# A change to a kernel

A Trainium2 kernel in Tile for eight cores. Each change is traced through the code before it is run; then its result is given, and at the end why.

## The inputs

From the reference program:

~~~python
kernel_name = 'mk_prb_d1_jaxref_r8_cccf64'
~~~

The reference program's inputs, by name, type and shape, before any split over the cores:

~~~text
L0_attn_h: bfloat16 [4, 512, 256]
L0_attn_w_q_a: bfloat16 [256, 192]
L0_attn_g_q_a: bfloat16 [192]
L0_attn_w_q_b: bfloat16 [192, 3072]
L0_attn_w_kv_a: bfloat16 [256, 128]
L0_attn_g_kv_a: bfloat16 [64]
L0_attn_w_kv_b: bfloat16 [64, 4096]
L0_attn_w_o: bfloat16 [2048, 256]
L0_ffn_router_w: bfloat16 [64, 256]
L0_ffn_w_gate: bfloat16 [64, 256, 96]
L0_ffn_w_up: bfloat16 [64, 256, 96]
L0_ffn_w_down: bfloat16 [64, 96, 256]
~~~

## The kernel

This version passes the check below.

~~~python
import numpy as np
import ml_dtypes
from concourse import mybir
import concourse.bass as bass
BF = mybir.dt.bfloat16
F32 = mybir.dt.float32
ALU = mybir.AluOpType
AF = mybir.ActivationFunctionType
AX = mybir.AxisListType
G8 = [list(range(8))]
ALL = ("core_a", "core_b", "hbm")
SCALE = 1.0 / float(np.sqrt(192.0))
def input_shard_spec():
    return {
        "L0_attn_h": (("core_a", "core_b"), None, None),
        "L0_attn_w_q_b": (None, ALL),
        "L0_attn_w_kv_b": (None, ALL),
        "L0_attn_w_o": (ALL, None),
        "L0_ffn_w_gate": (ALL, None, None),
        "L0_ffn_w_up": (ALL, None, None),
        "L0_ffn_w_down": (ALL, None, None),
    }
def _tables():
    bf = ml_dtypes.bfloat16
    p = np.arange(128)
    ident = np.eye(128)
    ones = np.ones((128, 128))
    strict = (p[:, None] < p[None, :]).astype(np.float64)
    iota1 = np.broadcast_to((np.arange(64) + 1)[None, :, None], (128, 64, 2)).reshape(128, 128)
    scan = np.broadcast_to((np.arange(8) > 0)[None, None, :], (128, 8, 8)).reshape(128, 64)
    e2 = np.concatenate([np.eye(64), np.eye(64)], 0)
    dsel = np.zeros((128, 4, 8))
    for c in range(4):
        dsel[0::2, c, 2 * c] = 1
        dsel[1::2, c, 2 * c + 1] = 1
    inv = 1.0 / 10000.0 ** (np.arange(0, 64, 2) / 64.0)
    def cs(pos):
        f = pos[..., None] * inv
        c = np.concatenate([np.cos(f), np.cos(f)], -1)
        s = np.concatenate([-np.sin(f), np.sin(f)], -1)
        return c, s
    kc, ks = cs((np.arange(4)[None, :] * 128 + p[:, None]).astype(np.float64))
    stat = np.concatenate(
        [ident, strict, iota1, scan, e2, dsel.reshape(128, 32), kc[..., 0:32].reshape(128, 128), ks.reshape(128, 256)], 1
    )
    dyn = []
    for h in range(2):
        pos = (np.arange(2)[:, None] * 256 + 2 * p[None, :] + h).reshape(256).astype(np.float64)
        c, s = cs(pos)
        r = np.arange(64)
        neg = np.where(p[None, :] > 2 * r[:, None] + h, -1e30, 0.0)
        dyn.append(np.concatenate([np.concatenate([c.T, c.T], 0), np.concatenate([s.T, s.T], 0), np.concatenate([neg, neg], 0)], 1))
    return stat.astype(bf), np.stack(dyn, 1).astype(bf)
ORDER = "a" + "mm" + "a" + "mm" + "ama" + "am" + "am" + "am" + "am" + "am" + "amm" + "am" + "am" + "mm" + "amamma" + "aaaa" + "1aaaam0"
def kernel(tc, ins, outs):
    nc = tc.nc
    from contextlib import ExitStack
    ET = mybir.EngineType
    with ExitStack() as es:
        es.enter_context(tc.manual_schedule(engines={ET.PE, ET.Activation, ET.DVE}))
        _Kernel(tc, ins, outs, es).run()
class _Kernel:
    def __init__(self, tc, ins, outs, es):
        self.tc, self.nc, self.ins, self.out, self.es = tc, tc.nc, ins, outs[0], es
        stat_np, dyn_np = _tables()
        self.stat_d = self.nc.inline_tensor(stat_np, name="cst_stat")
        self.dyn_d = self.nc.inline_tensor(dyn_np, name="cst_dyn")
        self.nstat = stat_np.shape[1]
        self.pool = es.enter_context(tc.sbuf_pool(name="sb", bufs=1))
        self.dpool = es.enter_context(tc.sbuf_pool(name="dp", bufs=1))
        self.t1p = es.enter_context(tc.sbuf_pool(name="t1p", bufs=2))
        self.ppool = es.enter_context(tc.sbuf_pool(name="pt", bufs=6))
        self.wk = es.enter_context(tc.psum_pool(name="wk", bufs=2))
        self.sp = es.enter_context(tc.psum_pool(name="sp", bufs=3))
        self.op = es.enter_context(tc.psum_pool(name="op", bufs=1))
    def W(self, dt=F32):
        return self.wk.tile([128, 512 if dt == F32 else 1024], dt, name="w", tag="w")
    def S(self, dt=F32):
        return self.sp.tile([128, 512 if dt == F32 else 1024], dt, name="s", tag="s")
    def O(self, i, dt=F32):
        return self.op.tile([128, 512 if dt == F32 else 1024], dt, name=f"o{i}", tag=f"o{i}")
    def T(self, shape, dt=BF, name=None):
        return self.pool.tile(shape, dt, name=name)
    def gather(self, dst, src, stream):
        with self.tc.collective(replica_groups=G8, shared_outs=[dst], sems=1, stream=stream) as cc:
            (s0,) = cc.sems
            n = cc.remote_dma_broadcast_einops(dst, src, remote_sem=s0, repeat="R p f -> S p R f")
            cc.wait_inc(s0, n, acquire=[dst])
    def a2a(self, dst, src, stream):
        with self.tc.collective(replica_groups=G8, shared_outs=[dst], sems=1, stream=stream) as cc:
            (s0,) = cc.sems
            n = cc.remote_dma_broadcast_einops(dst, src, remote_sem=s0, rearrange="R p S f -> S p R f")
            cc.wait_inc(s0, n, acquire=[dst])
    def run(self):
        self.fin = self.T([128, 2, 256], BF, "fin")
        self.every = self.T([128, 2, 8, 256], BF, "every")
        self.ax = self.T([128, 2, 256], F32, "ax")
        self.front()
        a = self.attention()
        m = self.moe()
        for who in ORDER:
            if who in "01":
                self.final(int(who))
            else:
                next({"a": a, "m": m}[who], None)
    def warm(self, n):
        for _ in range(n):
            self.nc.tensor.matmul(self.dm[:], self.ones[:], self.warmr[:], start=True, stop=True)
    def front(self):
        nc, T, ins = self.nc, self.T, self.ins
        x = ins["L0_attn_h"]
        wqb = ins["L0_attn_w_q_b"]
        pev = wqb[:, :].rearrange("r (i d) -> r i d", i=2)
        cst = T([128, self.nstat], BF, "cst")
        xb = T([128, 4, 256], BF, "xb")
        self.xo = xo = T([128, 2, 256], BF, "xo")
        wq0 = T([128, 384], BF, "wq0")
        wq1 = T([64, 384], BF, "wq1")
        wkv = T([64, 512], BF, "wkv")
        wo = T([128, 2, 256], BF, "wo")
        pay = T([128, 384], BF, "pay")
        rt = T([64, 256], BF, "rt")
        wqa = T([128, 2, 192], BF, "wqa")
        wkva = T([128, 2, 128], BF, "wkva")
        gq = T([128, 192], BF, "gq")
        gk = T([128, 64], BF, "gk")
        dyn = T([128, 640], BF, "dyn")
        self.wg = wg = T([128, 4, 4, 96], BF, "wg")
        self.wu = wu = T([128, 4, 4, 96], BF, "wu")
        self.wd = wd = T([96, 8, 256], BF, "wd")
        hs = nc.scalar.partition_id() % 2
        nc.sync.dma_start(out=cst[:, 0:128], in_=self.stat_d[:, 0:128])
        nc.scalar.dma_start(
            out=xo[:].unsqueeze(2),
            in_=x[0, :, :].rearrange("(j p h) f -> p j h f", j=2, h=2)[:, :, bass.ds(hs, 1), :],
        )
        nc.sync.dma_start(out=rt[:], in_=ins["L0_ffn_router_w"][:, :])
        nc.sync.dma_start(out=wq0[:], in_=wqb[0:128, :])
        nc.sync.dma_start(out=wq1[:], in_=wqb[128:192, :])
        nc.sync.dma_start(out=wkv[:], in_=ins["L0_attn_w_kv_b"][:, :])
        nc.sync.dma_start(out=xb[:], in_=x[0, :, :].rearrange("(t p) f -> p t f", p=128))
        nc.sync.dma_start(out=wqa[:], in_=ins["L0_attn_w_q_a"][:, :].rearrange("(c p) o -> p c o", c=2))
        nc.sync.dma_start(out=pay[:, 128:256].rearrange("p (i d) -> p i d", i=2), in_=pev[0:128, :, 128:192])
        nc.sync.dma_start(out=pay[64:128, 256:384].rearrange("p (i d) -> p i d", i=2), in_=pev[128:192, :, 128:192])
        nc.sync.dma_start(out=wkva[:], in_=ins["L0_attn_w_kv_a"][:, :].rearrange("(c p) o -> p c o", c=2))
        nc.sync.dma_start(out=cst[:, 128:], in_=self.stat_d[:, 128:])
        nc.sync.dma_start(out=gq[:], in_=ins["L0_attn_g_q_a"][:].unsqueeze(0).to_broadcast([128, 192]))
        nc.sync.dma_start(out=gk[:], in_=ins["L0_attn_g_kv_a"][:].unsqueeze(0).to_broadcast([128, 64]))
        nc.sync.dma_start(out=wo[:], in_=ins["L0_attn_w_o"][:, :].rearrange("(i p) o -> p i o", i=2))
        o = 0
        def cut(n):
            nonlocal o
            o += n
            return cst[:, o - n : o]
        ident, strict, iota1, scan, e2, dsel, kcos, ksin = (cut(n) for n in (128, 128, 128, 64, 64, 32, 128, 256))
        self.ident, self.strict, self.iota1, self.scan, self.e2, self.dsel = ident, strict, iota1, scan, e2, dsel
        self.qcos, self.qsin, self.neg = dyn[:, 0:256], dyn[:, 256:512], dyn[:, 512:640]
        self.warmr = T([128, 512], BF, "warmr")
        self.ones = ones = T([128, 128], BF, "ones")
        nc.vector.memset(ones[:], 1.0)
        nc.vector.memset(self.warmr[:], 1.0)
        nh = T([128, 8], F32, "nh")
        nc.gpsimd.memset(nh[:], -0.5)
        self.kk = kk = T([128, 4, 130], BF, "kk")
        nc.gpsimd.memset(kk[:, :, 128:129], 1.0)
        self.hm = T([96, 2, 4, 64, 2], BF, "hm")
        self.zs = T([128, 8, 8], BF, "zs")
        self.part = T([128, 2, 8, 256], BF, "part")
        nc.gpsimd.memset(self.zs[:], 0.0)
        nc.gpsimd.memset(self.hm[:], 0.0)
        for j in range(2):
            nc.gpsimd.memset(self.part[:, j, 4:8, :], 0.0)
        self.dm = self.O(2)
        self.warm(8)
        st = T([128, 6, 6], F32, "st")
        mv = T([128, 6, 2], F32, "mv")
        nm = T([128, 6], F32, "nm")
        ve = T([128, 6], F32, "ve")
        rs = T([128, 6], F32, "rs")
        nmr = T([128, 2], F32, "nmr")
        xc = T([128, 6, 256], BF, "xc")
        ve6 = T([128, 6], F32, "ve6")
        rr = T([128, 6], F32, "rr")
        m6 = T([128, 6], F32, "m6")
        ms = T([128, 8], F32, "ms")
        sq = T([128, 192], BF, "sq")
        pr = self.O(0, BF)
        for c in range(2):
            nc.tensor.transpose(pr[:, c * 64 : c * 64 + 64], rt[:, c * 128 : c * 128 + 128], ident[0:64, 0:64])
        wrT = T([128, 2, 64], BF, "wrT")
        nc.scalar.copy(wrT[:], pr[:, 0:128].rearrange("p (c n) -> p c n", c=2))
        pto = self.S(BF)
        for j in range(2):
            for c in range(2):
                nc.tensor.transpose(pto[:, c * 256 + j * 128 : c * 256 + j * 128 + 128], xo[:, j, c * 128 : c * 128 + 128], ident)
        xoT = T([128, 2, 256], BF, "xoT")
        nc.scalar.copy(xoT[:], pto[:, 0:512].rearrange("p (c n) -> p c n", c=2))
        for j in range(2):
            nc.vector.bn_stats(st[:, j, :], xo[:, j, :])
        for j in range(2):
            nc.vector.bn_aggr(mv[:, j, :], st[:, j, :])
        nc.vector.tensor_scalar_add(ve[:, 0:2], mv[:, 0:2, 1], 1e-5)
        nc.gpsimd.tensor_tensor(rs[:, 0:2], ve[:, 0:2], nh[:, 0:2], op=ALU.pow)
        nc.vector.tensor_scalar_mul(nm[:, 0:2], mv[:, 0:2, 0], -1.0)
        for j in range(2):
            nc.vector.tensor_scalar(xc[:, j, :], xo[:, j, :], mv[:, j, 0:1], None, op0=ALU.subtract)
        nc.vector.tensor_scalar_mul(ve6[:, 0:2], ve[:, 0:2], 1e-6)
        plg = self.O(1)
        for c in range(2):
            nc.tensor.matmul(plg[:, 256:320], ones[:], wrT[:, c, :], start=(c == 0), stop=(c == 1))
        pt = self.W(BF)
        for i in range(2):
            nc.tensor.transpose(pt[:, i * 192 : i * 192 + 128], wq0[:, i * 192 : i * 192 + 128], ident)
            nc.tensor.transpose(pt[:, i * 192 + 128 : i * 192 + 192], wq1[:, i * 192 : i * 192 + 128], ident[0:64, 0:64])
        self.warm(2)
        wsb = T([128, 64], F32, "wsb")
        nc.vector.tensor_copy(wsb[:], plg[:, 256:320])
        for j in range(2):
            for c in range(2):
                nc.tensor.matmul(plg[:, j * 64 : j * 64 + 64], xoT[:, c, j * 128 : j * 128 + 128], wrT[:, c, :], start=(c == 0), stop=(c == 1))
        ptc = self.S(BF)
        for j in range(2):
            for c in range(2):
                nc.tensor.transpose(ptc[:, c * 256 + j * 128 : c * 256 + j * 128 + 128], xc[:, j, c * 128 : c * 128 + 128], ident)
        for i in range(2):
            nc.tensor.transpose(pt[:, 384 + i * 64 : 448 + i * 64], wkv[:, i * 256 : i * 256 + 128], ident[0:64, 0:64])
            nc.tensor.transpose(pt[:, 512 + i * 64 : 576 + i * 64], wkv[:, i * 256 + 128 : i * 256 + 256], ident[0:64, 0:64])
        wT = T([128, 640], BF, "wT")
        self.xns = xns = T([128, 2, 4, 64], BF, "xns")
        lg = T([128, 2, 64], F32, "lg")
        mx = T([128, 2, 8], F32, "mx")
        Ms = T([128, 8, 2, 8], BF, "Ms")
        nb = T([128, 2], F32, "nb")
        ex = T([128, 2, 64], F32, "ex")
        em = T([128, 2, 64], F32, "em")
        Z = T([128, 2], F32, "Z")
        s8 = T([128, 2], F32, "s8")
        den = T([128, 2], F32, "den")
        rden = T([128, 2], F32, "rden")
        Ws = T([128, 8, 2, 8], BF, "Ws")
        qn = T([128, 2, 256], BF, "qn")
        nc.scalar.copy(wT[:], pt[:, 0:640])
        for j in range(2):
            nc.vector.scalar_tensor_tensor(lg[:, j, :], wsb[:], nm[:, j : j + 1], plg[:, j * 64 : j * 64 + 64], op0=ALU.mult, op1=ALU.add)
        nc.vector.tensor_tensor(nmr[:], nm[:, 0:2], rs[:, 0:2], op=ALU.mult)
        for j in range(2):
            nc.scalar.activation(xns[:, j], xo[:, j, :].rearrange("p (q c) -> p c q", c=4), AF.Identity, bias=nmr[:, j : j + 1], scale=rs[:, j : j + 1])
        for j in range(2):
            nc.vector.max(mx[:, j, :], lg[:, j, :])
        for j in range(2):
            nc.vector.tensor_scalar(Ms[:, :, j, :], lg[:, j, :].rearrange("p (s e) -> p s e", s=8), mx[:, j, 7:8], None, op0=ALU.is_ge)
        self.Mr = Mr = T([128, 8, 16], BF, "Mr")
        self.a2a(Mr[:], Ms[:].rearrange("p s j e -> p s (j e)"), "c")
        self.xall = xall = T([128, 8, 512], BF, "xall")
        self.gather(xall[:], xns[:].rearrange("p j c q -> p (j c q)"), "a")
        xcoT = T([128, 2, 256], BF, "xcoT")
        nc.vector.tensor_copy(xcoT[:], ptc[:, 0:512].rearrange("p (c n) -> p c n", c=2))
        nc.vector.scalar_tensor_tensor(nb[:], mx[:, :, 0], -1.0, rs[:, 0:2], op0=ALU.mult, op1=ALU.mult)
        for j in range(2):
            nc.scalar.activation(ex[:, j, :], lg[:, j, :], AF.Exp, bias=nb[:, j : j + 1], scale=rs[:, j : j + 1], accum_out=Z[:, j : j + 1])
        self.warm(4)
        pm = self.W()
        for i in range(2):
            wuk = wT[:, 384 + i * 64 : 448 + i * 64]
            nc.tensor.matmul(pm[:, i * 64 : i * 64 + 64], wT[:, i * 192 : i * 192 + 128], wuk, start=True, stop=True)
            nc.tensor.matmul(pm[0:64, 128 + i * 64 : 192 + i * 64], wT[:, i * 192 + 128 : i * 192 + 192], wuk, start=True, stop=True)
        nc.vector.tensor_copy(pay[:, 0:128], pm[:, 0:128])
        nc.vector.tensor_copy(pay[0:64, 256:384], pm[0:64, 128:256])
        self.wall = wall = T([128, 8, 384], BF, "wall")
        self.wvo = wvo = T([128, 8, 256], BF, "wvo")
        self.gather(wall[:], pay[:], "b")
        for hf in range(2):
            pa = slice(64 * hf, 64 * hf + 64)
            es_ = slice(4 * hf, 4 * hf + 4)
            for w_, nme in ((wg, "L0_ffn_w_gate"), (wu, "L0_ffn_w_up")):
                nc.gpsimd.tensor_copy(w_[64 * hf : 64 * hf + 1, 0, 0, 0:1], pay[64 * hf : 64 * hf + 1, 0:1])
                nc.sync.dma_start(out=w_[pa].rearrange("p e c f -> p e (c f)"), in_=ins[nme][es_, :, :].rearrange("e (p c) f -> p e (c f)", c=4))
        nc.gpsimd.tensor_copy(wd[0:1, 0, 0:1], pay[0:1, 256:257])
        nc.sync.dma_start(out=wd[:], in_=ins["L0_ffn_w_down"][:, :, :].rearrange("e f o -> f e o"))
        nc.scalar.dma_start(out=dyn[:].unsqueeze(1), in_=self.dyn_d[:, bass.ds(hs, 1), :])
        pq = self.S()
        for j in range(2):
            for c in range(2):
                nc.tensor.matmul(pq[:, j * 192 : j * 192 + 192], xcoT[:, c, j * 128 : j * 128 + 128], wqa[:, c, :], start=(c == 0), stop=(c == 1))
        for j in range(2):
            nc.scalar.activation(sq[:], pq[:, j * 192 : j * 192 + 192], AF.Square, accum_out=ms[:, j : j + 1])
        pm2 = self.O(0)
        for i in range(2):
            nc.tensor.matmul(pm2[i * 64 : i * 64 + 64, 0:256], wT[:, 512 + i * 64 : 576 + i * 64], wo[:, i, :], start=True, stop=True)
        self.warm(7)
        for t in range(2, 6):
            nc.vector.bn_stats(st[:, t, :], xb[:, t - 2, :])
        for t in range(2, 6):
            nc.vector.bn_aggr(mv[:, t, :], st[:, t, :])
        nc.vector.tensor_scalar_mul(nm[:, 2:6], mv[:, 2:6, 0], -1.0)
        nc.vector.tensor_scalar_add(ve[:, 2:6], mv[:, 2:6, 1], 1e-5)
        nc.gpsimd.tensor_tensor(rs[:, 2:6], ve[:, 2:6], nh[:, 2:6], op=ALU.pow)
        self.slots_a()
        self.slots_b()
        self.warm(2)
        nc.vector.scalar_tensor_tensor(m6[:, 0:2], ms[:, 0:2], 1.0 / 192, ve6[:, 0:2], op0=ALU.mult, op1=ALU.add)
        nc.gpsimd.tensor_tensor(rr[:, 0:2], m6[:, 0:2], nh[:, 0:2], op=ALU.pow)
        nc.vector.tensor_scalar_mul(ve6[:, 2:6], ve[:, 2:6], 1e-6)
        self.slots_c()
        self.build_D(0, 3)
        for j in range(2):
            nc.vector.scalar_tensor_tensor(qn[:, j, 0:192], pq[:, j * 192 : j * 192 + 192], rr[:, j : j + 1], gq[:], op0=ALU.mult, op1=ALU.mult)
        nc.vector.tensor_copy(qn[:, :, 192:256], qn[:, :, 128:192])
        self.build_D(3, 5)
        for j in range(2):
            nc.vector.scalar_tensor_tensor(
                em[:, j, :].rearrange("p (s e) -> p s e", s=8),
                ex[:, j, :].rearrange("p (s e) -> p s e", s=8),
                1.0,
                Ms[:, :, j, :],
                op0=ALU.mult,
                op1=ALU.mult,
                accum_out=s8[:, j : j + 1],
            )
        nc.vector.scalar_tensor_tensor(den[:], Z[:], 1e-20, s8[:], op0=ALU.mult, op1=ALU.add)
        nc.vector.reciprocal(rden[:], den[:])
        for j in range(2):
            nc.vector.tensor_scalar(Ws[:, :, j, :], em[:, j, :].rearrange("p (s e) -> p s e", s=8), rden[:, j : j + 1], None, op0=ALU.mult)
        self.build_D(5, 8)
        self.Wr = Wr = T([128, 8, 16], BF, "Wr")
        self.a2a(Wr[:], Ws[:].rearrange("p s j e -> p s (j e)"), "c")
        ptb = self.W(BF)
        xcT = T([128, 2, 512], BF, "xcT")
        for t in range(2, 6):
            nc.scalar.activation(xc[:, t, :], xb[:, t - 2, :], AF.Identity, bias=nm[:, t : t + 1])
        for t in range(4):
            for c in range(2):
                nc.tensor.transpose(ptb[:, c * 512 + t * 128 : c * 512 + t * 128 + 128], xc[:, 2 + t, c * 128 : c * 128 + 128], ident)
        self.qT = qT = T([128, 2, 256], BF, "qT")
        for c in range(2):
            nc.scalar.copy(xcT[:, c], ptb[:, c * 512 : c * 512 + 512])
        pkv = self.O(1)
        for t in range(4):
            for c in range(2):
                nc.tensor.matmul(pkv[:, t * 128 : t * 128 + 128], xcT[:, c, t * 128 : t * 128 + 128], wkva[:, c, :], start=(c == 0), stop=(c == 1))
        pqt = self.S(BF)
        for j in range(2):
            for c in range(2):
                nc.tensor.transpose(pqt[:, c * 256 + j * 128 : c * 256 + j * 128 + 128], qn[:, j, c * 128 : c * 128 + 128], ident)
        self.warm(5)
        pkv3 = pkv[:].rearrange("p (t d) -> p t d", t=4)
        for t in range(4):
            nc.scalar.activation(sq[:, 0:64], pkv3[:, t, 0:64], AF.Square, accum_out=ms[:, 2 + t : 3 + t])
        kp = T([128, 4, 64], F32, "kp")
        k1 = T([128, 4, 64], F32, "k1")
        k2 = T([128, 4, 64], F32, "k2")
        nc.scalar.copy(qT[:], pqt[:, 0:512].rearrange("p (c n) -> p c n", c=2))
        for t in range(4):
            nc.scalar.activation(kp[:, t, :], pkv3[:, t, 64:128], AF.Copy, scale=rs[:, 2 + t : 3 + t])
        pvo = T([128, 256], BF, "pvo")
        nc.scalar.copy(pvo[:], pm2[:, 0:256])
        self.gather(wvo[:], pvo[:], "b")
        nc.vector.scalar_tensor_tensor(m6[:, 2:6], ms[:, 2:6], 1.0 / 64, ve6[:, 2:6], op0=ALU.mult, op1=ALU.add)
        nc.gpsimd.tensor_tensor(rr[:, 2:6], m6[:, 2:6], nh[:, 2:6], op=ALU.pow)
        self.psw = psw = T([128, 8, 2, 2, 64], BF, "psw")
        for s, src, cp in ((0, wall[:, :, 128:256], nc.vector.tensor_copy), (1, wall[:, :, 256:384], nc.vector.tensor_copy)):
            lo = 64 * s
            v = src[lo:128].rearrange("p r (i t f) -> p r i t f", i=2, t=2)
            dst = psw[lo:128, :, s].rearrange("p r i (t f) -> p r i t f", t=2)
            for t in range(2):
                cp(dst[:, :, :, t, :], v[:, :, :, 1 - t, :])
        kc3 = kcos.rearrange("p (t d) -> p t d", t=4).unsqueeze(2).to_broadcast([128, 4, 2, 32])
        ks3 = ksin.rearrange("p (t d) -> p t d", t=4)
        nc.vector.tensor_tensor(k1[:].rearrange("p t (a d) -> p t a d", a=2), kp[:].rearrange("p t (a d) -> p t a d", a=2), kc3, op=ALU.mult)
        nc.vector.tensor_tensor(k2[:, :, 0:32], kp[:, :, 32:64], ks3[:, :, 0:32], op=ALU.mult)
        nc.vector.tensor_tensor(k2[:, :, 32:64], kp[:, :, 0:32], ks3[:, :, 32:64], op=ALU.mult)
        for t in range(4):
            nc.vector.scalar_tensor_tensor(kk[:, t, 64:128], pkv3[:, t, 0:64], rr[:, 2 + t : 3 + t], gk[:], op0=ALU.mult, op1=ALU.mult)
        nc.vector.tensor_tensor(kk[:, :, 0:64], k1[:], k2[:], op=ALU.add)
        self.kT = T([128, 2, 512], BF, "kT")
    def keys_T(self):
        nc, kk, kT = self.nc, self.kk, self.kT
        pkt = self.O(2, BF)
        for a in (1, 0):
            for t in range(4):
                for hf in range(2):
                    nc.tensor.transpose(pkt[64 * hf : 64 * hf + 64, a * 512 + t * 128 : a * 512 + t * 128 + 128], kk[:, t, a * 64 : a * 64 + 64], self.ident)
        nc.scalar.copy(kT[:, 0], pkt[:, 0:512])
        nc.vector.tensor_copy(kT[:, 1], pkt[:, 512:1024])
    def slots_a(self):
        nc, T, Mr = self.nc, self.T, self.Mr
        M5 = Mr[:].rearrange("p (b h) (j e) -> p b h j e", h=2, j=2)
        S2 = T([128, 4, 2, 8], BF, "S2")
        pre = T([128, 64], BF, "pre")
        nc.vector.tensor_tensor(S2[:], M5[:, :, 0], M5[:, :, 1], op=ALU.add)
        nc.vector.tensor_copy(self.zs[:, :, 1:8], S2[:].rearrange("p b j e -> p e (b j)")[:, :, 0:7])
        nc.vector.tensor_tensor_scan(pre[:], self.scan, self.zs[:].rearrange("p e k -> p (e k)"), 0.0, op0=ALU.mult, op1=ALU.add)
        self.S2, self.pre = S2, pre
    def slots_b(self):
        nc, S2, pre = self.nc, self.S2, self.pre
        self.pc = pc = self.W()
        nc.tensor.matmul(pc[:, 0:64], self.strict, S2[:].rearrange("p b j e -> p (b j e)"), start=True, stop=False)
        nc.tensor.matmul(pc[:, 0:64], self.ones[:], pre[:].rearrange("p (e k) -> p k e", e=8), start=False, stop=True)
    def slots_c(self):
        nc, T, Mr = self.nc, self.T, self.Mr
        cnt = T([128, 4, 2, 16], F32, "cnt")
        Pp = T([128, 4, 2, 16], BF, "Pp")
        M4 = Mr[:].rearrange("p (b h) f -> p b h f", h=2)
        pc3 = self.pc[:, 0:64].rearrange("p (b f) -> p b f", b=4)
        nc.vector.tensor_copy(cnt[:, :, 0, :], pc3)
        nc.vector.tensor_tensor(cnt[:, :, 1, :], pc3, M4[:, :, 0], op=ALU.add)
        nc.vector.scalar_tensor_tensor(
            Pp[:].rearrange("p b h f -> p (b h f)"),
            cnt[:].rearrange("p b h f -> p (b h f)"),
            1.0,
            Mr[:].rearrange("p r f -> p (r f)"),
            op0=ALU.add,
            op1=ALU.mult,
        )
        self.Pv = Pp[:].rearrange("p b h (j e) -> p (b h) j e", j=2)
        self.D = {}
        self.tiles = [(2 * b + h, j) for b in range(2) for j in range(2) for h in range(2)]
    def build_D(self, a, b):
        io3 = self.iota1.rearrange("p (s e) -> p s e", e=2).unsqueeze(1).to_broadcast([128, 4, 64, 2])
        for r, j in self.tiles[a:b]:
            d = self.dpool.tile([128, 4, 64, 2], BF, name=f"D{r}_{j}")
            pv = self.Pv[:, r, j, :].rearrange("p (c e) -> p c e", e=2).unsqueeze(2).to_broadcast([128, 4, 64, 2])
            self.nc.vector.tensor_tensor(d[:], io3, pv, op=ALU.is_equal)
            self.D[r, j] = d
    def moe(self):
        nc, T, D, tiles = self.nc, self.T, self.D, self.tiles
        nt = len(tiles)
        pg = [self.W(), self.W()]
        for n_, (r, j) in enumerate(tiles):
            for c in range(4):
                for hf in range(2):
                    nc.tensor.matmul(
                        pg[c // 2][64 * hf : 64 * hf + 64, (c % 2) * 256 : (c % 2) * 256 + 256],
                        self.xall[:, r, j * 256 + c * 64 : j * 256 + c * 64 + 64],
                        D[r, j][:].rearrange("p c s e -> p (c s e)")[:, hf * 256 : hf * 256 + 256],
                        start=(n_ == 0 and c % 2 == 0),
                        stop=(n_ == nt - 1),
                        skip_group_check=True,
                    )
            if n_ % 2:
                yield
        xbT = T([128, 4, 256], BF, "xbT")
        for h in range(2):
            nc.scalar.copy(xbT[:, 2 * h : 2 * h + 2, :], pg[h][:].rearrange("p (c n) -> p c n", c=2))
        pw = self.W()
        for c in range(4):
            for n_, (r, j) in enumerate(tiles):
                nc.tensor.matmul(
                    pw[:, c * 8 : c * 8 + 8],
                    D[r, j][:, c].rearrange("p s e -> p (s e)"),
                    self.Wr[:, r, j * 8 : j * 8 + 8],
                    start=(n_ == 0),
                    stop=(n_ == nt - 1),
                )
        ws0 = T([128, 32], F32, "ws0")
        wsl = T([128, 4], F32, "wsl")
        nc.vector.tensor_tensor(ws0[:], pw[:, 0:32], self.dsel, op=ALU.mult)
        nc.vector.reduce_sum(wsl[:], ws0[:].rearrange("p (c e) -> p c e", c=4), axis=AX.X)
        yield
        xbv = xbT[:].rearrange("p k (c s e) -> p k c e s", c=2, e=2)
        pgu = [self.W(), self.W()]
        for e in range(4):
            for k, w_ in enumerate((self.wg, self.wu)):
                for c in range(4):
                    for hf in range(2):
                        pa = slice(64 * hf, 64 * hf + 64)
                        nc.tensor.matmul(
                            pgu[hf][0:96, k * 256 + e * 64 : k * 256 + e * 64 + 64],
                            w_[pa, e, c, :],
                            xbv[pa, c, e // 2, e % 2, :],
                            start=(c == 0),
                            stop=(c == 3),
                        )
            if e == 1:
                yield
        th = T([96, 2, 256], F32, "th")
        ga = T([96, 2, 256], F32, "ga")
        hm = self.hm
        for hf in range(2):
            nc.scalar.activation(th[:, hf, :], pgu[hf][0:96, 0:256], AF.Tanh, scale=0.5)
        for hf in range(2):
            nc.vector.scalar_tensor_tensor(ga[:, hf, :], th[:, hf, :], 1.0, pgu[hf][0:96, 0:256], op0=ALU.add, op1=ALU.mult)
            gav = ga[:, hf, :].rearrange("p (c e s) -> p c e s", c=2, e=2)
            puv = pgu[hf][0:96, 256:512].rearrange("p (c e s) -> p c e s", c=2, e=2)
            for el in range(2):
                nc.vector.scalar_tensor_tensor(hm[:, el, 2 * hf : 2 * hf + 2, :, el], gav[:, :, el], 0.5, puv[:, :, el], op0=ALU.mult, op1=ALU.mult)
        yield
        DT = T([128, 4, nt, 128], BF, "DT")
        def dt(c):
            pd = self.W(BF)
            for q, (r, j) in enumerate(tiles):
                nc.tensor.transpose(pd[:, q * 128 : q * 128 + 128], D[r, j][:, c].rearrange("p s e -> p (s e)"), self.ident)
            nc.vector.tensor_copy(DT[:, c].rearrange("p q n -> p (q n)"), pd[:])
        dt(0)
        yield
        dt(1)
        yield
        yb = T([128, 4, 256], BF, "yb")
        for c2 in range(2):
            py = self.W()
            for c1 in range(2):
                for i in range(2):
                    c = 2 * c2 + c1
                    nc.tensor.matmul(py[:, c1 * 256 : c1 * 256 + 256], hm[:, i, c].rearrange("p s e -> p (s e)"), self.wd[:, 2 * c + i, :], start=(i == 0), stop=(i == 1))
            for c1 in range(2):
                c = 2 * c2 + c1
                if c1:
                    nc.scalar.activation(yb[:, c, :], py[:, c1 * 256 : c1 * 256 + 256], AF.Copy, scale=wsl[:, c : c + 1])
                else:
                    nc.vector.tensor_scalar(yb[:, c, :], py[:, c1 * 256 : c1 * 256 + 256], wsl[:, c : c + 1], None, op0=ALU.mult)
        yield
        dt(2)
        yield
        dt(3)
        yield
        self.moe_ = moe = T([128, 2, 256], BF, "moe")
        for j in (1, 0):
            for r2 in range(2):
                pp = self.W()
                for r1 in range(2):
                    r = 2 * r2 + r1
                    for c in range(4):
                        nc.tensor.matmul(pp[:, r1 * 256 : r1 * 256 + 256], DT[:, c, tiles.index((r, j)), :], yb[:, c, :], start=(c == 0), stop=(c == 3))
                nc.vector.tensor_copy(self.part[:, j, 2 * r2 : 2 * r2 + 2, :].rearrange("p r f -> p (r f)"), pp[:])
                yield
            with self.tc.collective(replica_groups=G8, shared_outs=[moe[:, j, :]], shared_ins=[self.part[:, j]], sems=1, stream="ca"[j]) as cc:
                (s0,) = cc.sems
                n = cc.remote_dma_broadcast_einops(moe[:, j, :], self.part[:, j], remote_sem=s0, reduce="R p S f -> S p f", op=ALU.add)
                cc.wait_inc(s0, n, acquire=[moe[:, j, :]], acquire_for_writing=[self.part[:, j]])
            yield
    def queries(self):
        nc, T, wall, qT, t1p, psw = self.nc, self.T, self.wall, self.qT, self.t1p, self.psw
        self.X = X = T([128, 8, 256], BF, "X")
        self.Y = Y = T([128, 8, 256], BF, "Y")
        qc2 = self.qcos.unsqueeze(1).to_broadcast([128, 2, 256])
        qs2 = self.qsin.unsqueeze(1).to_broadcast([128, 2, 256])
        for g in range(4):
            P1, PA, P2 = (self.O(0), self.O(1), self.O(2)) if g % 2 else (self.S(), self.S(), self.S())
            for i in range(2):
                r = 2 * g + i
                cs_ = slice(i * 256, i * 256 + 256)
                nc.tensor.matmul(P1[:, cs_], wall[:, r, 128:256], qT[:, 0, :], start=True, stop=False)
                nc.tensor.matmul(PA[:, cs_], wall[:, r, 0:128], qT[:, 0, :], start=True, stop=False)
                nc.tensor.matmul(P1[:, cs_], wall[64:128, r, 256:384], qT[64:128, 1, :], start=False, stop=True)
                nc.tensor.matmul(PA[:, cs_], wall[0:64, r, 256:384], qT[0:64, 1, :], start=False, stop=True)
            for i in range(2):
                r = 2 * g + i
                cs_ = slice(i * 256, i * 256 + 256)
                nc.tensor.matmul(P2[:, cs_], psw[:, r, 0].rearrange("p i f -> p (i f)"), qT[:, 0, :], start=True, stop=False)
                nc.tensor.matmul(P2[:, cs_], psw[64:128, r, 1].rearrange("p i f -> p (i f)"), qT[64:128, 1, :], start=False, stop=True)
            if g == 0:
                self.keys_T()
            t1 = t1p.tile([128, 2, 256], BF, name="t1")
            t2 = t1p.tile([128, 2, 256], BF, name="t2")
            Xg = X[:, 2 * g : 2 * g + 2, :]
            nc.vector.tensor_tensor(t1[:], P1[:].rearrange("p (i n) -> p i n", i=2), qc2, op=ALU.mult)
            nc.scalar.copy(Y[:, 2 * g : 2 * g + 2, :], PA[:].rearrange("p (i n) -> p i n", i=2))
            if g < 2:
                nc.vector.tensor_tensor(t2[:], P2[:].rearrange("p (i n) -> p i n", i=2), qs2, op=ALU.mult)
            else:
                tb = t1p.tile([128, 2, 256], BF, name="tb")
                nc.scalar.copy(tb[:], P2[:].rearrange("p (i n) -> p i n", i=2))
                nc.vector.tensor_tensor(t2[:], tb[:], qs2, op=ALU.mult)
            nc.vector.tensor_tensor(Xg, t1[:], t2[:], op=ALU.add)
            yield
    def attention(self):
        nc, T, X, kT, kk = self.nc, self.T, None, self.kT, self.kk
        yield from self.queries()
        X, Y = self.X, self.Y
        neg, e2 = self.neg, self.e2
        def home(hd):
            return (hd // 8, hd % 8) if hd % 8 < 7 else (2, hd // 8)
        pend = None
        for j in (1, 0):
            O = [self.O(i) for i in range(3)]
            fresh = [True] * 3
            units = [(0, 128, None), (1, 128, None), (2, 128, 0), (3, 64, 0)] if j else [(0, 128, 0), (1, 64, 0)]
            rl = T([128, 16], F32, f"rl{j}")
            on = T([128, 16, 64], BF, f"on{j}")
            oT = T([128, 8, 128], BF, f"oT{j}")
            def pv(un, kt, nq, ck, Ps):
                for hf in range(2):
                    for a in range(4):
                        bk, sl = home(2 * (ck * 4 + a) + hf)
                        dst = O[bk][:, sl * 65 : sl * 65 + 65]
                        nc.tensor.matmul(
                            dst if nq == 128 else dst[64:128],
                            Ps[hf][:, a * nq : a * nq + nq],
                            kk[:, kt, 64:129],
                            start=fresh[bk],
                            stop=un == len(units) - 1,
                            skip_group_check=True,
                        )
                        fresh[bk] = False
                if un < len(units) - 1:
                    return
                for bk, n, sl, h0 in ((ck, 7, 0, 8 * ck), (2, 1, ck, 8 * ck + 7)):
                    ov = O[bk][:, sl * 65 : (sl + n) * 65].rearrange("p (a d) -> p a d", d=65)
                    nc.vector.reciprocal(rl[:, h0 : h0 + n], ov[:, :, 64])
                    nc.vector.tensor_tensor(on[:, h0 : h0 + n, :], ov[:, :, 0:64], rl[:, h0 : h0 + n].unsqueeze(2).to_broadcast([128, n, 64]), op=ALU.mult)
            def outp(ck):
                pot = self.W(BF)
                for r in range(4):
                    nc.tensor.transpose(pot[:, r * 128 : r * 128 + 128], on[:, 8 * ck + 2 * r : 8 * ck + 2 * r + 2, :].rearrange("p a d -> p (a d)"), self.ident)
                nc.vector.tensor_copy(oT[:, 4 * ck : 4 * ck + 4].rearrange("p r n -> p (r n)"), pot[:, 0:512])
            last = None
            for ck in range(2):
                pr_ = slice(ck * 4, ck * 4 + 4)
                for un, (kt, nq, dg) in enumerate(units):
                    ps = [self.S(), self.S()]
                    q0 = j * 128 + (128 - nq)
                    svs = [ps[hf][:, 0 : 4 * nq].rearrange("p (a n) -> p a n", a=4) for hf in range(2)]
                    pas = [slice(64 * hf, 64 * hf + 64) for hf in range(2)]
                    ksl = slice(kt * 128, kt * 128 + 128)
                    for hf in range(2):
                        nc.tensor.matmul(svs[hf], kT[pas[hf], 0, ksl], X[pas[hf], pr_, q0 : q0 + nq], start=True, stop=False)
                    if dg is not None:
                        for hf in range(2):
                            nc.tensor.matmul(svs[hf][:, :, 0:64], neg[pas[hf], :], e2[pas[hf], :].unsqueeze(1).to_broadcast([64, 4, 64]), start=False, stop=False)
                    for hf in range(2):
                        nc.tensor.matmul(svs[hf], kT[pas[hf], 1, ksl], Y[pas[hf], pr_, q0 : q0 + nq], start=False, stop=True)
                    Ps = []
                    for hf in range(2):
                        P = self.ppool.tile([128, 512], BF, name="P")
                        nc.scalar.activation(P[:, 0 : 4 * nq], ps[hf][:, 0 : 4 * nq], AF.Exp, scale=SCALE)
                        Ps.append(P)
                    if pend is not None:
                        pend()
                    pend = lambda a=(un, kt, nq, ck, Ps), f=pv: f(*a)
                    yield
                    if last is not None and un == 1:
                        last()
                        last = None
                last = lambda ck=ck, f=outp: f(ck)
            pend()
            pend = None
            last()
            yield
            pf = self.W()
            for r in range(8):
                nc.tensor.matmul(pf[:, 0:256], oT[:, r, :], self.wvo[:, r, :], start=(r == 0), stop=(r == 7))
            nc.vector.tensor_tensor(self.ax[:, j, :], pf[:, 0:256], self.xo[:, j, :], op=ALU.add)
            yield
    def final(self, j):
        nc = self.nc
        nc.vector.tensor_tensor(self.fin[:, j, :], self.ax[:, j, :], self.moe_[:, j, :], op=ALU.add)
        self.gather(self.every[:, j], self.fin[:, j, :], "b")
        ov = self.out[:, :, :].rearrange("b (j p h) f -> j p b h f", j=2, h=2)
        nc.sync.dma_start(out=ov[j], in_=self.every[:, j].rearrange("p (b h) f -> p b h f", h=2))
~~~

## The check

Each version is built for the chip and then run in the instruction-level simulator with its race detector on. The run must end, and the outputs must be finite and agree with the reference within bounds. A version can fail by a data race, a semaphore race, a deadlock, NaN or inf, wrong values, a read of memory that it has not written, or a refusal by the build. The simulator fills memory that was never written with NaN and refuses most reads of bytes that still belong to an earlier tile. Tile gives a tile its slot at its first write; tiles of one tag take their slots in the order in which the code first writes them, while other ready work may be reordered; a deadlock over slots is found when the kernel is built.

## Change 1, to the kernel above

~~~diff
--- before.py
+++ after.py
@@ -51,7 +51,7 @@
         neg = np.where(p[None, :] > 2 * r[:, None] + h, -1e30, 0.0)
         dyn.append(np.concatenate([np.concatenate([c.T, c.T], 0), np.concatenate([s.T, s.T], 0), np.concatenate([neg, neg], 0)], 1))
     return stat.astype(bf), np.stack(dyn, 1).astype(bf)
-ORDER = "a" + "mm" + "a" + "mm" + "ama" + "am" + "am" + "am" + "am" + "am" + "amm" + "am" + "am" + "mm" + "amamma" + "aaaa" + "1aaaam0"
+ORDER = "mm" + "a" + "mm" + "a" + "m" + "aa" + "a" + "mamamamamamamma" + "m" + "a" + "m" + "amam" + "aaam" + "1" + "a" + "0"
 def kernel(tc, ins, outs):
     nc = tc.nc
     from contextlib import ExitStack
@@ -331,7 +331,7 @@
         for t in range(4):
             for c in range(2):
                 nc.tensor.transpose(ptb[:, c * 512 + t * 128 : c * 512 + t * 128 + 128], xc[:, 2 + t, c * 128 : c * 128 + 128], ident)
-        self.qT = qT = T([128, 2, 256], BF, "qT")
+        self.qT = qT = T([128, 3, 256], BF, "qT")
         for c in range(2):
             nc.scalar.copy(xcT[:, c], ptb[:, c * 512 : c * 512 + 512])
         pkv = self.O(1)
@@ -342,14 +342,17 @@
         for j in range(2):
             for c in range(2):
                 nc.tensor.transpose(pqt[:, c * 256 + j * 128 : c * 256 + j * 128 + 128], qn[:, j, c * 128 : c * 128 + 128], ident)
-        self.warm(5)
         pkv3 = pkv[:].rearrange("p (t d) -> p t d", t=4)
         for t in range(4):
             nc.scalar.activation(sq[:, 0:64], pkv3[:, t, 0:64], AF.Square, accum_out=ms[:, 2 + t : 3 + t])
         kp = T([128, 4, 64], F32, "kp")
         k1 = T([128, 4, 64], F32, "k1")
         k2 = T([128, 4, 64], F32, "k2")
-        nc.scalar.copy(qT[:], pqt[:, 0:512].rearrange("p (c n) -> p c n", c=2))
+        nc.gpsimd.memset(qT[64:128, 1, :], 0.0)
+        nc.gpsimd.memset(qT[0:64, 2, :], 0.0)
+        nc.scalar.copy(qT[:, 0, :], pqt[:, 0:256])
+        nc.scalar.copy(qT[0:64, 1, :], pqt[0:64, 256:512])
+        nc.scalar.copy(qT[64:128, 2, :], pqt[64:128, 256:512])
         for t in range(4):
             nc.scalar.activation(kp[:, t, :], pkv3[:, t, 64:128], AF.Copy, scale=rs[:, 2 + t : 3 + t])
         pvo = T([128, 256], BF, "pvo")
@@ -358,6 +361,7 @@
         nc.vector.scalar_tensor_tensor(m6[:, 2:6], ms[:, 2:6], 1.0 / 64, ve6[:, 2:6], op0=ALU.mult, op1=ALU.add)
         nc.gpsimd.tensor_tensor(rr[:, 2:6], m6[:, 2:6], nh[:, 2:6], op=ALU.pow)
         self.psw = psw = T([128, 8, 2, 2, 64], BF, "psw")
+        nc.gpsimd.memset(psw[0:64, :, 1], 0.0)
         for s, src, cp in ((0, wall[:, :, 128:256], nc.vector.tensor_copy), (1, wall[:, :, 256:384], nc.vector.tensor_copy)):
             lo = 64 * s
             v = src[lo:128].rearrange("p r (i t f) -> p r i t f", i=2, t=2)
@@ -541,13 +545,13 @@
                 cs_ = slice(i * 256, i * 256 + 256)
                 nc.tensor.matmul(P1[:, cs_], wall[:, r, 128:256], qT[:, 0, :], start=True, stop=False)
                 nc.tensor.matmul(PA[:, cs_], wall[:, r, 0:128], qT[:, 0, :], start=True, stop=False)
-                nc.tensor.matmul(P1[:, cs_], wall[64:128, r, 256:384], qT[64:128, 1, :], start=False, stop=True)
-                nc.tensor.matmul(PA[:, cs_], wall[0:64, r, 256:384], qT[0:64, 1, :], start=False, stop=True)
+                nc.tensor.matmul(P1[:, cs_], wall[:, r, 256:384], qT[:, 2, :], start=False, stop=True)
+                nc.tensor.matmul(PA[:, cs_], wall[:, r, 256:384], qT[:, 1, :], start=False, stop=True)
             for i in range(2):
                 r = 2 * g + i
                 cs_ = slice(i * 256, i * 256 + 256)
                 nc.tensor.matmul(P2[:, cs_], psw[:, r, 0].rearrange("p i f -> p (i f)"), qT[:, 0, :], start=True, stop=False)
-                nc.tensor.matmul(P2[:, cs_], psw[64:128, r, 1].rearrange("p i f -> p (i f)"), qT[64:128, 1, :], start=False, stop=True)
+                nc.tensor.matmul(P2[:, cs_], psw[:, r, 1].rearrange("p i f -> p (i f)"), qT[:, 2, :], start=False, stop=True)
             if g == 0:
                 self.keys_T()
             t1 = t1p.tile([128, 2, 256], BF, name="t1")
~~~

### Trace

1. The diff, hunk by hunk.
- `ORDER` is a new string of `a`, `m`, `1`, `0` steps. It sets the program order on PE, Activation and DVE, and with it the `w`, `s`, `o0`..`o2` slots.
- `qT` grows from `[128, 2, 256]` to `[128, 3, 256]`, 512 more bytes per partition.
- `self.warm(5)`, five matmuls into `self.dm` (tag `o2`), goes.
- One ACT copy into `qT` becomes three, with two GpSimd memsets for the empty halves.
- A GpSimd memset fills `psw[0:64, :, 1]`.
- In `queries`, three 64-row matmuls per head pair become 128-row ones, with planes 1 and 2 of `qT`.

2. Who writes each byte of `qT`? Plane 0 comes from `pqt[:, 0:256]`. Plane 1 rows 0-63 come from `pqt[0:64, 256:512]` and rows 64-127 from a memset. Plane 2 rows 0-63 come from a memset and rows 64-127 from `pqt[64:128, 256:512]`. All three planes are covered. `pqt` is `[128, 1024]` in BF, and both halves of its c=1 columns are written from `qn[:, j, 128:256]`. Columns 192:256 of `qn` duplicate 128:192, as `nc.vector.tensor_copy(qn[:, :, 192:256], qn[:, :, 128:192])` shows.

3. Are the wider stationary operands written and finite? `wall[:, r, 256:384]` comes from `pay[:, 256:384]`. Rows 0-63 are `nc.vector.tensor_copy(pay[0:64, 256:384], pm[0:64, 128:256])` and rows 64-127 the DMA from `pev[128:192, :, 128:192]`. For PA, rows 64-127 meet zeros in plane 1. For P1, rows 0-63 meet zeros in plane 2. For P2, rows 0-63 of `psw[:, r, 1]` are the memset zeros and rows 64-127 the swapped copies. The sums equal the old ones.

4. Are the new operands legal? The memsets run on GpSimd over SBUF. The Trainium skill's PSUM page bars GpSimd only from PSUM, and those writes are in `qT` and `psw`. The ACT copies keep the partition start, 0 to 0 and 64 to 64. The memset halves and the copied halves are disjoint, and Tile orders the matmul behind each writer it overlaps. Growth of 512 bytes is small.

5. Does removing `warm(5)` take a wait away? It only wrote `self.dm`, whose result nobody reads. The next user of `o2` is `keys_T` with `pkt = self.O(2, BF)`. Closed.

6. The steps of `moe`. m1-m4 are the two-tile groups, m5 `xbT` and `pw`, m6 the first half of `pgu`, m7 the rest with `hm`. m8 and m9 are `dt(0)` and `dt(1)`, m10 `yb`, m11 and m12 `dt(2)` and `dt(3)`. m13 and m14 are `pp` for j=1, m15 its collective, m16 and m17 `pp` for j=0, m18 its collective. That makes 18.

7. The steps of `attention`. a1-a4 are g=0..3. For j=1 there are 2 × 4 units, a5-a12; then a13 is `pend()` with `last()`, and a14 is `pf` and the write of `self.ax[:, 1, :]`. For j=0 there are 2 × 2 units, a15-a18; a19 is `pend()` with `last()`, and a20 writes `self.ax[:, 0, :]`. That makes 20.

8. The new string by hand. `mm a mm a m aa a` gives m1 m2 a1 m3 m4 a2 m5 a3 a4 a5. `mamamamamamamma` is six pairs `ma` and then `mma`: m6 a6 m7 a7 m8 a8 m9 a9 m10 a10 m11 a11 m12 m13 a12. Then `m a m` is m14 a13 m15, `amam` is a14 m16 a15 m17, and `aaam` is a16 a17 a18 m18. `1`, `a`, `0` give final(1), a19, final(0). The totals are 18 m and 19 a.

9. Can tag `w` (2 slots) deadlock? Tiles held across a step are `pg` (m1 to m5) and `pgu` (m6 to m7). Attention takes `w` first in `outp` at a10, then at a13 and a14, all after m7. `pw` is first written after both copies out of `pg`. No program-order cycle.

10. Tags `s` and `o`. a1 and a3 take three `s` tiles, read within the step; attention units take two and exponentiate them within the step. `o0`..`o2` for j=1 are first written by `pv` at a6 and last read at a13; j=0 first writes them at a16. `P` has 6 slots, and at most two units of two tiles are alive. Closed.

11. Does final(1) have its inputs? `self.ax[:, 1, :]` is written at a14 and `moe_[:, 1, :]` is received at m15, both earlier. Yes.

12. Does final(0) have its inputs? `moe_[:, 0, :]` arrives by m18. For `self.ax[:, 0, :]` the only writer is `nc.vector.tensor_tensor(self.ax[:, j, :], pf[:, 0:256], self.xo[:, j, :], op=ALU.add)` with j=0, in a20. The string stops at a19, which ends on the yield before `pf = self.W()`. In `run` nothing drains the generators after the loop. The passing string held 23 a, 19 before `1` and four after, so a20 ran there before `0`.

13. What then happens? `final(0)` runs `nc.vector.tensor_tensor(self.fin[:, j, :], self.ax[:, j, :], ...)` over columns of `ax` that nothing has written. `ax` is one tile with `bufs=1` and its own name; j=1 gave it a slot at a14, so the build has an address. Those bytes are NaN fill, and the sum would carry NaN into `every` and the output.

14. Weighing. The zero-padded operands hold up, and the slot order shows no cycle. The certain fault on every schedule is the missing twentieth attention step: half of `ax` is read without ever being written. The read comes first and NaN is its consequence, so the forecast is the unwritten read, with NaN as the nearby alternative label. The one reservation is the hand count of the long `ma` run, where one more pair would supply a20.

Verdict before the run: it reads memory that it has not written, or goes out of bounds (chance of passing: 32 in 100).

### Result

The version read memory that it had not written, or went out of bounds.

~~~text
concourse.bass_interp.WorkerFailure: Worker process crashed during simulation: 1 (exit code 1), 2 (exit code 1), 5 (exit code 1), 6 (exit code 1), 8 (exit code 1)
Worker 1 raised RuntimeError: Attempt to read data for sbuf tensor ax_119 (id: 8) accessed memory that's uninitialized
(The other workers' errors are in this exception's `raised`, and on stderr.)
~~~

## Trying a fix

Step 12 of the trace found this: the new `ORDER` holds 19 `a`, while the write of `self.ax[:, 0, :]` sits in the twentieth step, a20. The uninitialized sbuf tensor `ax_119` in worker 1's message is that tile, read by `final(0)`. One more `a` before `0` supplies the write.

~~~diff
--- before.py
+++ after.py
@@ -52,5 +52,5 @@
         dyn.append(np.concatenate([np.concatenate([c.T, c.T], 0), np.concatenate([s.T, s.T], 0), np.concatenate([neg, neg], 0)], 1))
     return stat.astype(bf), np.stack(dyn, 1).astype(bf)
-ORDER = "mm" + "a" + "mm" + "a" + "m" + "aa" + "a" + "mamamamamamamma" + "m" + "a" + "m" + "amam" + "aaam" + "1" + "a" + "0"
+ORDER = "mm" + "a" + "mm" + "a" + "m" + "aa" + "a" + "mamamamamamamma" + "m" + "a" + "m" + "amam" + "aaam" + "1" + "aa" + "0"
 def kernel(tc, ins, outs):
     nc = tc.nc
~~~

With 20 `a` the second `pf` and its add into `self.ax[:, 0, :]` run before `final(0)`, and the 18 `m` stay. The added step takes one `w` tile after every `moe` tile of that tag has been read, and allocates nothing in SBUF. The zero-padded planes of `qT` and `psw` are fully written. The remaining risk is a fault in the late collectives that the early stop hid, which looks small. Chance of passing: 90 in 100.

The patched version passed the check.

The run confirms that the second `pf` step, run before `0`, closes the unwritten read, and that no second fault was hidden behind it in the check. It did not test each hunk of the change alone, and the patched version was not run on a chip. The patch cures the fault: the program now computes the missing half of `ax`. It gives up no part of the change beyond the letter count of `ORDER`.

## Why change 1 failed

The deciding rule comes from the code: each `a` or `m` of `ORDER` is one `next` on a generator, and `run` drains nothing after its loop. The earlier kernel kept these lines safe with 23 `a`: the first one after `1` was the twentieth step, and the three spare `next` calls returned `None`. A chip would be harmed as well: it would add leftover SBUF bytes and gather them into the output.

The trace in hindsight. Step 12 decided it: 19 attention steps against the 20 that `self.ax[:, 0, :]` needs.

Step 9 is false in "first in `outp` at a10". The call `last()` stands after the `yield` of the unit with `un == 1`, so it runs on the next resume, a11. The conclusion there survives, since a11 also follows m7.

Step 10 dates the first writes of `o0`..`o2` to a6 and a16, which holds for `o0` and `o2` only. By `home`, `o1` takes heads 8 to 14, so `pv` first writes it in the units with `ck` = 1, at a10 for j=1 and at a18 for j=0. The conclusion there survives, since a18 also follows the last read at a13.

The result settles the reservation in step 14 about the long `ma` run: six pairs, no twentieth step. As step 14 forecast, the read was refused before any NaN was reported. The patched version keeps the padded `qT` and `psw` operands that steps 2 to 4 cleared.

To carry over. When a change rewrites a string that steps Python generators, count the yields up to each write that a later consumer reads, and compare that with the number of letters ahead of that consumer, above all when earlier spare steps are trimmed.
